# A change to a kernel

A Trainium2 kernel in raw Bass. Each change is traced through the code before it is run; then its result is given, and at the end why.

## The inputs

From the reference program:

~~~python
kernel_name = 'mk_xattn_ffn_d1_seqx_r4_4fec20'
~~~

The reference program's inputs, by name, type and shape:

~~~text
x: float32 [2, 1024, 256]
ctx_1024: float32 [2, 64, 256]
mask_BxS2_bk0: bool [2, 64]
L0_xattn_ln_x_w: float32 [256]
L0_xattn_ln_x_b: float32 [256]
L0_xattn_ln_l_w: float32 [256]
L0_xattn_ln_l_b: float32 [256]
L0_xattn_Wq: float32 [256, 512]
L0_xattn_Wkv: float32 [256, 1024]
L0_xattn_q_scale: float32 [64]
L0_xattn_k_scale: float32 [64]
L0_xattn_Wo: float32 [512, 256]
L0_xattn_ln_o_w: float32 [256]
L0_xattn_ln_o_b: float32 [256]
L0_ffn_router_w: float32 [256, 16]
L0_ffn_expert_bias: float32 [16]
L0_ffn_shared_w1: float32 [1, 256, 1024]
L0_ffn_shared_w2: float32 [1, 256, 1024]
L0_ffn_shared_w3: float32 [1, 1024, 256]
L0_ffn_routed_w1: float32 [16, 256, 256]
L0_ffn_routed_w2: float32 [16, 256, 256]
L0_ffn_routed_w3: float32 [16, 256, 256]
~~~

## The kernel

This version passes the check below. Parts that the changes do not touch are left out, as marked.

~~~python
from contextlib import ExitStack
import concourse.bass as bass
from concourse import mybir
F32 = mybir.dt.float32
F32R = mybir.dt.float32r
I32 = mybir.dt.int32
ACT = mybir.ActivationFunctionType
ALU = mybir.AluOpType
AX = mybir.AxisListType
B, S, D = 2, 1024, 256
M = 64
H, DH = 8, 64
INNER = H * DH
P = 128
DK = D // P
TQ = S // P
TK = TQ + 1
NT = B * TQ
BH = B * H
QC = 512
CH = S // QC
# ... lines 22 to 28 left out
RCOL = 32
RT = P // RCOL
# ... lines 31 to 36 left out
PAIRS = B * H // 2
NCH = PAIRS * CH
BATCH = 3
# ... lines 40 to 43 left out
TURNS = 5
LAST = 3
ADDS = TK - LAST
def wait(eng, sem, value):
    if isinstance(value, int) and value <= 0:
        return
    eng.wait_ge(sem, value)
def build(nc, x, ctx, mask, ln_x_w, ln_x_b, ln_l_w, ln_l_b, wq, wkv, q_scale, k_scale, wo,
          ln_o_w, ln_o_b, router_w, expert_bias, sw1, sw2, sw3, rw1, rw2, rw3, out, dbg=None):
    es = ExitStack()
    def sb(name, shape, dt=F32, stack=es):
        return stack.enter_context(nc.sbuf_tensor(name, shape, dt))
    def sem(name):
        return es.enter_context(nc.semaphore(name))
# ... lines 58 to 60 left out
    ident = sb("ident", [P, P])
# ... lines 62 to 80 left out
    wqkv = sb("wqkv", [P, DK, 3 * INNER], stack=first)
    xin = sb("xin", [P, 2, D], stack=first)
    xn2 = sb("xn2", [P, 2, D], stack=first)
    xT = sb("xT", [P, 2, DK, P], stack=first)
    sq = sb("sq", [P, 2, INNER], stack=first)
    ssq = sb("ssq", [P, 2 * H], stack=first)
# ... lines 87 to 100 left out
    if nc.sbuf_bytes_remaining > first_end:
        early.enter_context(nc.sbuf_tensor("rest_of_first", [P, (nc.sbuf_bytes_remaining - first_end) // 4], F32))
# ... lines 103 to 105 left out
    vn = sb("vn", [P, TK, B, INNER], stack=att)
    k_hi, k_lo, q_hi, q_lo = [], [], [], []
# ... lines 108 to 112 left out
    neg_max = sb("neg_max", [P, S], F32R, att)
    acc = sb("acc", [P, 2, 2, QC], stack=att)
    tail = sb("tail", [P, 2, QC], stack=att)
# ... lines 116 to 119 left out
    zneg = sb("zneg", [P, 2, DH], stack=att)
    maskrow = sb("maskrow", [P, B, M], F32R, att)
    firstrow = sb("firstrow", [P, P], F32R, att)
    ones_r = sb("ones_r", [P, P], F32R, att)
    mx = sb("mx", [P, 2, TQ, CH + 1], stack=att)
    mm = sb("mm", [P, 2, TQ], stack=att)
    own_tile = sb("own_tile", [P, TQ], stack=att)
# ... lines 127 to 137 left out
    if nc.sbuf_bytes_remaining > att_end:
        ffn.enter_context(nc.sbuf_tensor("rest_of_att", [P, (nc.sbuf_bytes_remaining - att_end) // 4], F32))
# ... lines 140 to 144 left out
    rt.enter_context(nc.sbuf_tensor("below_consts", [P, CST_AT // 4], F32))
# ... lines 146 to 151 left out
    onehot = [sb(f"onehot{k}", [P, NT, E], stack=rt) for k in range(TOP)]
    logits = sb("logits", [P, RR, B * P], stack=rt)
    score = sb("score", [P, NT, E], stack=rt)
    sel = sb("sel", [P, NT, E], stack=rt)
    work = [sb(f"work{k}", [P, NT, E], stack=rt) for k in range(2)]
    best = sb("best", [P, NT], stack=rt)
# ... lines 158 to 170 left out
    posf = sb("posf", [P, NT], stack=rt)
    rt_bytes = below_bytes - nc.sbuf_bytes_remaining
    PER_E = 4 * DK * 2 * HID
# ... lines 174 to 178 left out
    bank = [es.enter_context(nc.psum_tensor(f"bank{i}", [P, 512], F32)) for i in range(8)]
    ident_made, ln_loaded, w_loaded = sem("ident_made"), sem("ln_weights_loaded"), sem("projections_loaded")
    consts_loaded, consts_made, masks_made = sem("consts_loaded"), sem("consts_made"), sem("masks_made")
    xs_zeroed = sem("xs_zeroed")
    x_loaded, var_ready, rs_ready = sem("x_loaded"), sem("var_ready"), sem("rs_ready")
    xnorm_ready, xt_turned, xT_ready = sem("xnorm_ready"), sem("xt_turned"), sem("xT_ready")
    q_made, k_made, v_made = sem("q_made"), sem("k_made"), sem("v_made")
    sq_ready, ssq_ready, nrm_ready = sem("sq_ready"), sem("ssq_ready"), sem("nrm_ready")
    q_used, k_used, v_used = sem("q_used"), sem("k_used"), sem("v_used")
    ring_made, ring_used, hi_ready = sem("ring_made"), sem("ring_used"), sem("hi_ready")
    neg_ready, neg_row = sem("neg_ready"), sem("neg_row")
# ... lines 190 to 205 left out
    slot_turned, slotT_ready, w_placed, rh_made = (sem("slot_turned"), sem("slotT_ready"), sem("w_placed"),
                                                   sem("rh_made"))
    rsil_ready, rg_ready, ry_made, yo_ready = sem("rsil_ready"), sem("rg_ready"), sem("ry_made"), sem("yo_ready")
    yo_stored = [sem(f"yo_stored{i}") for i in range(2)]
# ... lines 210 to 220 stand in the diff
        for c in range(4):
            body(c, 0, c)
        with eng.Fori(1, NS // 4) as i:
            for c in range(4):
# ... lines 225 to 253 stand in the diff
                ring_put("sum", 2 * i - 1)
    ring_put("sum", NCH - 1)
    def ring_freed(n):
        return sum(key[0] != "sum" for key in ring_order[:n])
    def ring_kept(n):
        return sum(key[0] == "sum" for key in ring_order[:max(n, 0)])
# ... lines 260 to 265 stand in the diff
    EARLY = FIRST
    COUNT_AT = TQ - FIRST + 4
    def beside(n):
        t = FIRST + n
        return t if n >= 0 and t < TQ else None
    def y_bank(t):
        if t < EARLY:
            return ring_bank(ring_at[("sum", NCH - 3 + t)])
        return bank[2] if t == EARLY else bank[6]
    def turn_bank(t):
        return y_bank(t) if t < EARLY else bank[7]
    block = es.enter_context(nc.Block())
    @block.sync
    def _(sp):
        c = consts_loaded
        def load_x(t, kind):
            wait(sp, xnorm_ready, t)
            for b in range(B):
                if kind == "latent":
                    sp.dma_start(xin[:, b, :], x[b, bass.ds(t * P, P), :]).then_inc(x_loaded, 16)
                else:
                    for r in range(P // M):
                        sp.dma_start(xin[r * M:(r + 1) * M, b, :], ctx[b, :, :]).then_inc(x_loaded, 16)
        load_x(0, "latent")
        for k in range(DK):
            sp.dma_start(wqkv[:, k, 0:INNER], wq[k * P:(k + 1) * P, :]).then_inc(w_loaded, 16)
            sp.dma_start(wqkv[:, k, INNER:], wkv[k * P:(k + 1) * P, :]).then_inc(w_loaded, 16)
        for r in range(2):
            sp.dma_start(qks[r * DH:(r + 1) * DH, 0:1], q_scale.rearrange("(p a) -> p a", a=1)).then_inc(c, 16)
            sp.dma_start(qks[r * DH:(r + 1) * DH, 1:2], k_scale.rearrange("(p a) -> p a", a=1)).then_inc(c, 16)
        for b in range(B):
            sp.dma_start(mask_i[:, b:b + 1], mask[b, :].rearrange("(m a) -> m a", a=1)).then_inc(c, 16)
        for r in (0, DH):
            sp.dma_start(maskrow_i[r:r + 1, :, :], mask.rearrange("(a b) m -> a b m", a=1)).then_inc(c, 16)
        sp.dma_start(ebias[:, :], expert_bias.rearrange("(a d) -> a d", a=1).to_broadcast([P, E])).then_inc(c, 16)
        sp.dma_start(wr[:, :, 0:E], router_w.rearrange("(k p) e -> p k e", p=P)).then_inc(c, 16)
        with sp.Fori(1, TQ) as t:
            load_x(t, "latent")
        load_x(TQ, "context")
# ... lines 305 to 307 left out
        for w, src in enumerate((sw1, sw2)):
            sp.dma_start(w12s[:, :, w, :], src[0].rearrange("(k p) h -> p k h", p=P)).then_inc(w12s_loaded, 16)
        def spread_sums(m):
            sp.wait_ge(sum_kept, m + 1)
            wait(sp, rec_ready, m)
            for rows in (LOW, HIGH):
                sp.dma_start(spread[rows, :], rec[rows.start:rows.start + 1, m % 2, :]
                             .rearrange("a (p c) -> a p c", c=2 * QC // P)).then_inc(sum_spread, 16)
        def repeat_rec(m):
# ... lines 317 to 319 left out
            for h, rows in enumerate((LOW, HIGH)):
                sp.dma_start(rec[rows, m % 2, :], rec_dram[m % 2:m % 2 + 1, h * QC:(h + 1) * QC].to_broadcast([DH, QC]))\
# ... lines 322 to 325 left out
        sp.wait_ge(scores_made, 2 * SLOTS * (PAIRS - 1))
        sp.dma_start(wo_sb[:, :, :], wo.rearrange("(k p) d -> p k d", p=P)).then_inc(c_loaded, 16)
        sp.dma_start(lno[:, 0, :], ln_o_w.rearrange("(a d) -> a d", a=1).to_broadcast([P, D])).then_inc(c_loaded, 16)
        sp.dma_start(lno[:, 1, :], ln_o_b.rearrange("(a d) -> a d", a=1).to_broadcast([P, D])).then_inc(c_loaded, 16)
        def load_res(t):
            wait(sp, xres_used, t - 1)
# ... lines 332 to 362 left out
        sp.wait_ge(scattered, 16 * NT * TOP)
        def slot(s, i, c):
            if inside(s + 3):
                wait(sp, slot_turned, s)
# ... lines 367 to 380 left out
        sp.wait_ge(out_stored, 16 * NT)
    @block.gpsimd
    def _(pool):
# ... lines 384 to 392 left out
        def deviations(made, count, ready, twice=False):
            pool.wait_ge(made, count)
# ... lines 395 to 408 left out
        def stage_a(t):
            deviations(var_ready, t + 2, rs_ready, not (isinstance(t, int) and t == TQ - 1))
# ... lines 411 to 436 left out
        for m in range(NCH):
# ... lines 438 to 442 left out
            if m >= 2:
                pool.wait_ge(ring_made, ring_at[("sum", m - 2)] + 1)
            pool.wait_ge(probs_ready, 2 * (n + 2))
            g.tensor_tensor(acc[:, m % 2, :, :], prob[:, n % PROBS, :, :], prob[:, (n + 1) % PROBS, :, :],
                            ALU.add).then_inc(summed, 1)
            for kt in range(2, ADDS):
                pool.wait_ge(probs_ready, 2 * (n + kt + 1))
                pool.wait_ge(summed, ADDS * m + kt - 1)
                g.tensor_tensor(acc[:, m % 2, :, :], acc[:, m % 2, :, :], prob[:, (n + kt) % PROBS, :, :],
# ... lines 452 to 456 left out
            g.tensor_tensor(acc[:, m % 2, :, :], acc[:, m % 2, :, :], tail[:, :, :], ALU.add).then_inc(summed, 1)
# ... lines 458 to 473 left out
        for n in range(NT):
# ... lines 475 to 479 left out
        for n in range(NT):
            wait(pool, combined, n - NGAT + 1)
# ... lines 482 to 486 left out
    def _(pe):
        mm_ = nc.tensor.matmul
        pe.wait_ge(ident_made, 1)
        def turn_x(t):
# ... lines 491 to 522 stand in the diff
            if u >= RING:
                wait(pe, ring_used, ring_freed(u + 1 - RING))
                wait(pe, sum_kept, ring_kept(u + 1 - RING))
            return ring_bank(u)
# ... lines 527 to 532 stand in the diff
            for a in range(n):
                last = nc.tensor.transpose(dst[:, a * P:(a + 1) * P], src[:, first + a, b, cols], ident[:, :])
            last.then_inc(ring_made, 1)
# ... lines 536 to 565 stand in the diff
            p = i % 2
            c, kt = divmod(s, TK)
            n = SLOTS * i + s
            keys, queries = slice(kt * P, (kt + 1) * P), slice(c * QC, (c + 1) * QC)
            two = bank[2 * (n % 2)], bank[2 * (n % 2) + 1]
# ... lines 571 to 584 stand in the diff
        def weigh(n):
            m, kt = divmod(n, TK)
# ... lines 587 to 592 stand in the diff
                else:
                    wait(pe, o_kept, m)
            for h, rows in enumerate((LOW, HIGH)):
                last = mm_(bank[O_BANK][rows, :], vn[:, kt, b, (2 * j + h) * DH:(2 * j + h + 1) * DH],
                           prob[:, n % PROBS, h, :], start=(kt == 0), stop=(kt == TK - 1))
            last.then_inc(pv_done, 1)
        def total(m):
            dst = ring_slot("sum", m)
            pe.wait_ge(summed, ADDS * (m + 1))
# ... lines 602 to 611 stand in the diff
                pe.wait_ge(o_ready, NCH - 1)
                pe.wait_ge(sum_kept, NCH - 2)
            if t == TQ // 2:
                pe.wait_ge(o_ready, NCH)
            if t > EARLY:
                pe.wait_ge(y_used, t)
            for c in range(B):
                for j in range(4):
                    last = mm_(y_bank(t)[:, c * D:(c + 1) * D], on[:, t, c, j * P:(j + 1) * P], wo_sb[:, j, :],
                               start=(c == 0 and j == 0), stop=(j == 3), skip_group_check=True)
            last.then_inc(y_made, 1)
        def stage_b(i):
# ... lines 624 to 639 stand in the diff
                        weigh(n)
                if f == PHASES:
                    total(2 * i)
                if f == 0 and i:
                    total(2 * i - 1)
                if not more and f > PHASES:
                    project_o(f - PHASES - 1)
        for i in range(PAIRS):
            stage_b(i)
        for a in range(BATCH):
            weigh(SLOTS * PAIRS - BATCH + a)
        project_o(EARLY)
        total(NCH - 1)
        def turn_xf(t):
# ... lines 654 to 658 left out
            for c in range(B):
                for k in range(DK):
                    last = nc.tensor.transpose(turn_bank(t)[:, (c * DK + k) * P:(c * DK + k + 1) * P],
                                               xf[:, 2 * t + c, k * P:(k + 1) * P], ident[:, :])
            last.then_inc(xf_turned, 1)
        def route():
            pe.wait_ge(xf_moved, TQ)
            pe.wait_ge(y_used, TQ)
            for r in range(RR):
                for k in range(DK):
                    for i in range(RT):
                        t = RT * r + i
                        last = mm_(bank[6][i * RCOL:(i + 1) * RCOL, r * B * P:(r + 1) * B * P], wr[:, k, :],
                                   xfT[:, k, 2 * t * P:(2 * t + 2) * P], start=(k == 0), stop=(k == DK - 1),
                                   skip_group_check=True)
            last.then_inc(logits_made, 1)
        def turn_logits():
            pe.wait_ge(logits_ready, 1)
            for r in range(RR):
                for c in range(B):
                    j = B * r + c
                    last = nc.tensor.transpose(bank[7][:, j * P:(j + 1) * P], logits[:, r, c * P:(c + 1) * P],
                                               ident[:, :])
# ... lines 682 to 684 left out
        def count_tokens():
# ... lines 686 to 688 left out
            mm_(bank[6][:, 0:E], upper[:, :], taken[:, :], start=True, stop=True)
            mm_(bank[7][:, 0:E], allones[:, :], taken[:, :], start=True, stop=True).then_inc(counts_made, 1)
        def hidden(g, u):
            n = SU * g + u
            wait(pe, hid_ready, n - 1)
            for w in range(2):
                for k in range(DK):
                    last = mm_(bank[2 * (u % 2) + w][:, :], w12s[:, k, w, u * P:(u + 1) * P],
                               xfT[:, k, bass.ds(g * GR, GR)], start=(k == 0), stop=(k == DK - 1))
            last.then_inc(hid_made, 1)
        def down(g, u, beside_pair=None):
# ... lines 700 to 704 left out
            if u == 0:
                wait(pe, ysh_added, g)
# ... lines 707 to 713 left out
        def shared(g):
            pe.wait_ge(xf_moved, 2 * g + 2)
            for u in range(SU):
# ... lines 717 to 721 left out
                if now is not None and now <= EARLY:
# ... lines 723 to 728 left out
                if now is not None:
# ... lines 730 to 738 left out
        def turn_slot(s, i, c):
            pe.wait_ge(slot_loaded[c % 4], 16 * (i + c // 4 + 1))
            for k in range(DK):
                last = nc.tensor.transpose(bank[c % 2][:, k * P:(k + 1) * P], xsl[:, c % 4, k * P:(k + 1) * P],
                                           ident[:, :])
            last.then_inc(slot_turned, 1)
        def slot_hidden(s, p):
            pe.wait_ge(slotT_ready, s + 1)
            pe.wait_ge(w_placed, s + 1)
            wait(pe, rg_ready, s - 1)
            for j in range(2 * HID // P):
                for k in range(DK):
                    last = mm_(bank[2 + p][:, j * P:(j + 1) * P], w_slot[:, p, k, j * P:(j + 1) * P], xsT[:, p, k, :],
                               start=(k == 0), stop=(k == DK - 1))
            last.then_inc(rh_made, 1)
        def slot_down(s, p):
            e = nc.tensor.value_load(exps[0:1, bass.ds(s, 1)], min_val=0, max_val=E - 1)
            pe.wait_ge(rg_ready, s + 1)
            wait(pe, yo_ready, s - 1)
            for k in range(HID // P):
                last = mm_(bank[6 + p][:, 0:D], rgT[:, p, k * P:(k + 1) * P], w3r[:, e, k, :],
# ... lines 760 to 773 left out
    def _(act):
        a = nc.scalar.activation
        for kind, vecs in enumerate(((ln_l_w, ln_l_b), (ln_x_w, ln_x_b))):
            for i, vec in enumerate(vecs):
                for k in range(DK):
                    act.dma_start(lnw[:, kind, i, k:k + 1],
# ... lines 780 to 832 stand in the diff
            n = SLOTS * i + s
            kt = s % TK
            old = n - PROBS
            wait(act, pv_done, old + 1)
# ... lines 837 to 842 left out
            bias = maskf[:, i // (PAIRS // B):i // (PAIRS // B) + 1] if kt == TK - 1 else zero[:, :]
            for h in range(2):
                act.wait_ge(scores_made, 2 * n + h + 1)
                a(prob[:, n % PROBS, h, :], bank[2 * (n % 2) + h][:, :], ACT.Exp, bias=bias).then_inc(probs_ready, 1)
        def keep_sum(m):
            u = ring_at[("sum", m)]
            act.wait_ge(ring_made, u + 1)
            wait(act, o_ready, m - 1)
            a(rec[:, m % 2, :], ring_bank(u)[:, :], ACT.Copy).then_inc(sum_kept, 1)
# ... lines 852 to 868 stand in the diff
        for i in range(PAIRS):
            stage_b(i)
        def copy_xfT(t):
            act.wait_ge(xf_turned, t + 1)
            src = turn_bank(t)[:, :].rearrange("p (c k n) -> p k c n", c=B, k=DK)
            dst = xfT[:, :, 2 * t * P:(2 * t + 2) * P].rearrange("p k (c n) -> p k c n", c=B)
            a(dst, src, ACT.Copy).then_inc(xf_moved, 1)
        def copy_logits():
            act.wait_ge(logits_made, 1)
            a(logits[:, :, :], bank[6][:, :].rearrange("p (r n) -> p r n", r=RR), ACT.Copy).then_inc(logits_ready, 1)
        def make_scores():
            act.wait_ge(logits_turned, 1)
            for r in range(RR):
                src = bank[7][:, B * r * P:B * (r + 1) * P].rearrange("p (c i e) -> p i c e", c=B, e=RCOL)
                dst = score[:, RT * B * r:RT * B * (r + 1), :].rearrange("p (i c) e -> p i c e", c=B)
                last = a(dst, src[:, :, :, 0:E], ACT.Sigmoid)
# ... lines 885 to 887 left out
        def shared(g):
            for u in range(SU):
# ... lines 890 to 895 left out
                wait(act, hid_ready, n - 1)
                a(sil[:, u % 2, :], bank[2 * (u % 2)][:, :], ACT.Silu).then_inc(sil_ready, 1)
                if beside(n - 1) is not None:
# ... lines 899 to 901 left out
        def copy_slotT(s, p):
            act.wait_ge(slot_turned, s + 1)
            a(xsT[:, p, :, :], bank[p][:, 0:D].rearrange("p (k n) -> p k n", k=DK), ACT.Copy).then_inc(slotT_ready, 1)
        def slot_silu(s, p):
            act.wait_ge(rh_made, s + 1)
            wait(act, rg_ready, s - 1)
            a(sil[:, p, 0:HID], bank[2 + p][:, 0:HID], ACT.Silu).then_inc(rsil_ready, 1)
        def copy_result(s, p, before):
            act.wait_ge(ry_made, s + 1)
            wait(act, yo_stored[p], 16 * before)
            a(yo[:, p, :], bank[6 + p][:, 0:D], ACT.Copy).then_inc(yo_ready, 1)
# ... lines 913 to 924 left out
    def _(dve):
        v = nc.vector
        def variances(src, ready):
            for c in range(B):
                v.bn_stats(st[:, c, :], src(c))
            v.drain()
            for c in range(B):
                last = v.bn_aggr(mv[:, c, :], st[:, c, :])
            last.then_inc(ready, 1)
            v.drain()
        def normalise(dst, src, done):
# ... lines 936 to 945 stand in the diff
            dve.wait_ge(nrm_ready, n + 1)
            v.tensor_scalar(rnr[:, :], nrm[:, :], L2_EPS, None, ALU.max)
            v.drain()
            v.reciprocal(rnr[:, :], rnr[:, :])
# ... lines 950 to 956 stand in the diff
        dve.wait_ge(x_loaded, 32)
# ... lines 958 to 994 stand in the diff
        def reduce_round(i, r):
# ... lines 996 to 1024 stand in the diff
            wait(dve, summed, ADDS * m)
            v.tensor_tensor(tail[:, :, :], prob[:, n % PROBS, :, :], prob[:, (n + 1) % PROBS, :, :], ALU.add)
            v.drain()
            dve.wait_ge(probs_ready, 2 * (n + LAST))
            v.tensor_tensor(tail[:, :, :], tail[:, :, :], prob[:, (n + 2) % PROBS, :, :], ALU.add).then_inc(tail_ready, 1)
        def divide(m):
            i, c = divmod(m, CH)
            b, j = divmod(i, PAIRS // B)
            if m >= NCH - 2:
                u = ring_at[("sum", m)]
                dve.wait_ge(ring_made, u + 1)
                v.reciprocal(rec[:, m % 2, :], ring_bank(u)[:, :])
                v.drain()
                dve.wait_ge(pv_done, TK * (m + 1))
                o = bank[O_BANK][:, :]
# ... lines 1040 to 1042 left out
                o = o_raw[:, m % 2, :]
            v.tensor_tensor(on[:, 4 * c:4 * c + 4, b, j * P:(j + 1) * P], o.rearrange("p (t q) -> p t q", q=P),
                            rec[:, m % 2, :].rearrange("p (t q) -> p t q", q=P), ALU.mult).then_inc(o_ready, 1)
        def invert_sums(m):
# ... lines 1047 to 1057 stand in the diff
                if f == 0:
                    keep_neg(i)
                    if i:
# ... lines 1061 to 1072 stand in the diff
                    if f == first + 1 and 0 <= m < NCH - 2:
                        invert_sums(m)
                    if f == first + 2 and 0 <= m < NCH - 2:
                        divide(m)
            if more:
                negate(i + 1)
        for i in range(PAIRS):
# ... lines 1080 to 1082 left out
        def product(g, u):
            n = SU * g + u
            dve.wait_ge(sil_ready, n + 1)
            v.tensor_tensor(gsh[:, u % 2, :], sil[:, u % 2, :], bank[2 * (u % 2) + 1][:, :], ALU.mult).then_inc(hid_ready, 1)
        def add_shared(g):
            dve.wait_ge(ysh_made, g + 1)
            for j in range(2):
                rows = x2[:, 4 * g + 2 * j:4 * g + 2 * j + 2, :]
                last = v.tensor_tensor(rows, bank[4 + j][:, :].rearrange("p (c d) -> p c d", c=2), rows, ALU.add)
            last.then_inc(ysh_added, 1)
            v.drain()
        def stage_c(t):
            y = lambda c: y_bank(t)[:, c * D:(c + 1) * D]
            dve.wait_ge(y_made, t + 1)
            variances(y, cvar_ready)
            for c in range(B):
                last = v.scalar_tensor_tensor(yn[:, c, :], y(c), mv[:, c, 0:1], lno[:, 0, :], ALU.subtract, ALU.mult)
# ... lines 1100 to 1103 left out
            for c in range(B):
                last = v.scalar_tensor_tensor(x2[:, 2 * t + c, :], yn[:, c, :], rs[:, c, :], xres[:, t % 2, c, :],
                                              ALU.mult, ALU.add)
# ... lines 1107 to 1125 left out
        while beside(hid) is not None:
# ... lines 1127 to 1155 left out
        v.tensor_reduce(taken[:, :], work[0][:, :, :].rearrange("p n e -> p e n"), AX.X, ALU.add).then_inc(taken_ready, 1)
# ... lines 1157 to 1159 left out
        src, step = 1, 1
        while step < NT:
# ... lines 1162 to 1164 left out
            src, step = 1 - src, 2 * step
        before = work[src]
# ... lines 1167 to 1178 left out
        src, step = 0, 1
        while step < E:
# ... lines 1181 to 1183 left out
            src, step = 1 - src, 2 * step
# ... lines 1185 to 1224 left out
        def slot_product(s, p):
            dve.wait_ge(rsil_ready, s + 1)
            wait(dve, ry_made, s - 1)
            v.tensor_tensor(rgT[:, p, :], sil[:, p, 0:HID], bank[2 + p][:, HID:], ALU.mult).then_inc(rg_ready, 1)
# ... lines 1229 to 1246 left out
        done = 0
# ... lines 1248 to 1279 left out
~~~

## The check

Each version is built for the chip and then run in the instruction-level simulator with its race detector on. The run must end, and the outputs must be finite and agree with the reference within bounds. A version can fail by a data race, a semaphore race, a deadlock, NaN or inf, wrong values, a read of memory that it has not written, or a refusal by the build. The simulator fills memory that was never written with NaN and refuses most reads of bytes that still belong to an earlier tile. The race detector takes semaphore waits and drains, with what follows from them, as order. Queue order serves between TensorE's matmuls and transposes, except in the row-tile case below; on another engine it does not order a compute instruction's write after an earlier compute instruction's read, whatever the distance. It also counts as data races, when nothing orders them, two engines on one PSUM bank and 32-partition quadrant, reads included; two matmuls from different row tiles of one tiling mode into one bank and quadrant; and two Pool instructions in which different Q7 cores both read or both write the same 16 partitions, the cores being counted from each operand's start partition. A wait on an engine's compute instruction covers its earlier compute instructions. Most reads of SBUF or PSUM bytes last written under another tensor's name are refused, padding included.

## Change 1, to the kernel above

~~~diff
--- before.py
+++ after.py
@@ -210,11 +210,6 @@
     gathered = [sem(f"gathered{i}") for i in range(NGAT)]
     combined, out_stored = sem("combined"), sem("out_stored")
     NC_CONST = 10
-    def pair_loop(eng, body, n):
-        body(0)
-        with eng.Fori(1, n - 1) as t:
-            body(t)
-        body(n - 1)
     def inside(s):
         return not isinstance(s, int) or 0 <= s < NS
     def slot_loop(eng, body):
@@ -225,29 +220,64 @@
                 body(4 * i + c, i, c)
         for s in range(NS // 4 * 4, NS + 1):
             body(s, s // 4, s % 4)
-    ROUNDS = {1: (None, None, 0, 1), 2: (2, 3, 4, 5), 3: (6, 7, 8, 9), 4: (10, 11, 12, 13), 5: (14, 15, 16, None)}
-    NROUND = CH * TQ + 1
-    TURN_AT = {0: (0, 1), 1: (2, 3, 4)}
-    K_LEFT, K_RIGHT, Q_LEFT, Q_RIGHT, K_CTX = range(TURNS)
+    MASKED_ROUND = CH * TQ
+    K_LEFT, Q_LEFT, K_RIGHT, K_CTX, Q_RIGHT = range(TURNS)
+    TURN_AT = {0: (K_LEFT, Q_LEFT), 1: (K_RIGHT, K_CTX, Q_RIGHT)}
+    ROUNDS = {1: ((), (0,), (1,), (2,)), 2: ((3,), (4,), (5,), (6,)), 3: ((7,), (8,), (9,), (10,)),
+              4: ((11,), (12,), (13,), (14,)), 5: ((15,), (16,), (), ())}
+    HALF = TQ // CH
+    LATE_MASKED = MASKED_ROUND + 1
+    LATE_NEG = 2
+    FIRST_TURNS = {0: ((0, Q_RIGHT),), 1: ((1, K_LEFT), (1, Q_LEFT)), 2: ((1, K_RIGHT), (1, K_CTX), (1, Q_RIGHT))}
+    FIRST_ROUNDS = {0: (((0, 8),), ((0, 9),), ((0, 10),), ((0, 11),)),
+                    1: (((0, 12),), ((0, 13),), ((0, 14),), ((0, 15),)),
+                    2: (((0, LATE_MASKED),), (), ((1, 0),), ((1, 1),)),
+                    3: (((1, 2), (1, 3)), ((1, 4),), ((1, 5),), ((1, 6),)),
+                    4: (((1, 7), (1, 8)), ((1, 9),), ((1, 10),), ((1, 11),)),
+                    5: (((1, 12), (1, 13)), ((1, 14),), ((1, 15),), ((1, 16),))}
+    def phase_turns(i, f):
+        if i == 0:
+            return FIRST_TURNS.get(f, ())
+        return [(i + 1, g) for g in TURN_AT.get(f, ())] if i + 1 < PAIRS else []
+    def phase_rounds(i, f):
+        if i == 0:
+            return FIRST_ROUNDS[f]
+        if i + 1 == PAIRS:
+            return [()] * (BATCH + 1)
+        return [[(i + 1, r) for r in place] for place in ROUNDS.get(f, ((),) * (BATCH + 1))]
+    def masked_tiles(i, r):
+        if i == 0:
+            return {MASKED_ROUND: (0, HALF), LATE_MASKED: (HALF, TQ)}.get(r)
+        return (0, TQ) if r == MASKED_ROUND else None
+    def turn_cols(g):
+        if g == K_CTX:
+            return slice(S, S + P)
+        return slice(0, QC) if g in (K_LEFT, Q_LEFT) else slice(QC, S)
     ring_at, ring_order = {}, []
     def ring_put(*key):
         ring_at[key] = len(ring_order)
         ring_order.append(key)
     def ring_rounds(i, numbers):
         for r in numbers:
-            if r is not None:
-                ring_put("piece", i, r, 0)
-                ring_put("piece", i, r, 1)
-    for g in range(TURNS):
-        ring_put("turn", 0, g)
-    ring_rounds(0, range(NROUND))
+            ring_put("piece", i, r, 0)
+            ring_put("piece", i, r, 1)
+    ring_put("turn", 0, K_LEFT)
+    ring_put("turn", 0, Q_LEFT)
+    ring_rounds(0, (0, 2))
+    ring_put("turn", 0, K_RIGHT)
+    ring_rounds(0, (4, 6))
+    ring_put("turn", 0, K_CTX)
+    ring_rounds(0, (1, 3, 5, 7, MASKED_ROUND))
     for i in range(PAIRS):
         ring_put("neg", i)
         for f in range(CH * PHASES):
-            if i + 1 < PAIRS:
-                for g in TURN_AT.get(f, ()):
-                    ring_put("turn", i + 1, g)
-                ring_rounds(i + 1, ROUNDS.get(f, ()))
+            for turn in phase_turns(i, f):
+                ring_put("turn", *turn)
+            for a, place in enumerate(phase_rounds(i, f)):
+                if i == 0 and f == LATE_NEG and a == 1:
+                    ring_put("late_neg", 0)
+                for j, r in place:
+                    ring_rounds(j, (r,))
             if f == PHASES:
                 ring_put("sum", 2 * i)
             if f == 0 and i:
@@ -260,6 +290,23 @@
     def ring_bank(u):
         return bank[4 + u % RING]
     O_BANK = 7
+    X_BANK = 0
+    QKV_BANK = ((2, 3, 7), (1, 6))
+    CTX_BANK = ((None, 3, 7), (None, 2, 0))
+    LATE_BANKS = (1, 7, 0)
+    def late_bank(t):
+        return bank[LATE_BANKS[t % len(LATE_BANKS)]]
+    def qk_bank(n, c, i):
+        return bank[(QKV_BANK if n < NT else CTX_BANK)[c][i]]
+    def xT_of(n, c):
+        if n < NT and c == 1:
+            t = n // B
+            return acc[:, t // 4, t // 2 % 2, t % 2 * D:(t % 2 + 1) * D].rearrange("p (k n) -> p k n", k=DK)
+        return xT[:, c, :, :]
+    def sq_of(c, i):
+        return (sq, tail)[c][:, i, :]
+    def late_count(t):
+        return TQ + B + t + 1
     LOW, HIGH = slice(0, DH), slice(DH, P)
     GB = NG - 1
     FIRST = 2
@@ -491,32 +538,32 @@
             pe.wait_ge(xnorm_ready, t + 1)
             for c in range(B):
                 for k in range(DK):
-                    last = nc.tensor.transpose(bank[c][:, k * P:(k + 1) * P], xn2[:, c, k * P:(k + 1) * P], ident[:, :])
+                    last = nc.tensor.transpose(bank[X_BANK][:, c * D + k * P:c * D + (k + 1) * P],
+                                               xn2[:, c, k * P:(k + 1) * P], ident[:, :])
                 last.then_inc(xt_turned, 1)
-        def project(n, c, j):
-            made, used = ((q_made, q_used), (k_made, k_used), (v_made, v_used))[j]
+        def project(dst, n, c, j):
             pe.wait_ge(xT_ready, n + 1)
-            wait(pe, used, n - 1)
             for k in range(DK):
-                last = mm_(bank[2 + 3 * c + j][:, :], xT[:, c, k, :], wqkv[:, k, j * INNER:(j + 1) * INNER],
+                last = mm_(dst[:, :], xT_of(n, c)[:, k, :], wqkv[:, k, j * INNER:(j + 1) * INNER],
                            start=(k == 0), stop=(k == DK - 1))
-            last.then_inc(made, 1)
+            last.then_inc((q_made, k_made, v_made)[j], 1)
+        def project_tile(n, c, j):
+            wait(pe, *((q_used, n - 1), (k_used, n - 1), (v_used, n // B))[j])
+            project(bank[QKV_BANK[c][j]], n, c, j)
+        def project_late(t):
+            if t:
+                pe.wait_ge(v_used, late_count(t) - len(LATE_BANKS))
+            else:
+                pe.wait_ge(q_used, NT)
+            project(late_bank(t), B * t + 1, 1, 2)
         turn_x(0)
-        def stage_a(t):
+        pe.wait_ge(w_loaded, 16 * 2 * DK)
+        for t in range(TQ):
             for j in range(3):
-                project(2 * t, 0, j)
-            for j in range(2):
-                project(2 * t + 1, 1, j)
+                project_tile(2 * t, 0, j)
+            project_tile(2 * t + 1, 1, 0)
             turn_x(t + 1)
-            project(2 * t + 1, 1, 2)
-        pe.wait_ge(w_loaded, 16 * 2 * DK)
-        pair_loop(pe, stage_a, TQ)
-        for c in range(B):
-            for j in (1, 2):
-                project(NT + c, c, j)
-        pe.wait_ge(q_used, NT)
-        pe.wait_ge(k_used, NT + B)
-        pe.wait_ge(v_used, NT + B)
+            project_tile(2 * t + 1, 1, 1)
         pe.wait_ge(masks_made, 1)
         def ring_slot(*key):
             u = ring_at[key]
@@ -527,6 +574,8 @@
         def turn_heads(i, g):
             b, j = divmod(i, PAIRS // B)
             cols = slice(j * P, (j + 1) * P)
+            if g == K_CTX and b == 1 and j == 0:
+                pe.wait_ge(k_used, NT + B)
             src, first, n = {K_LEFT: (kn, 0, 4), K_RIGHT: (kn, 4, 4), K_CTX: (kn, TQ, 1),
                              Q_LEFT: (on, 0, 4), Q_RIGHT: (on, 4, 4)}[g]
             dst = ring_slot("turn", i, g)
@@ -536,30 +585,38 @@
         def piece_round(i, r):
             p, b = i % 2, i // (PAIRS // B)
             two = [ring_slot("piece", i, r, h) for h in range(2)]
-            if r < CH * TQ:
+            if masked_tiles(i, r) is None:
                 t, c = divmod(r, CH)
                 if r == 0:
                     pe.wait_ge(ring_used, ring_freed(ring_at[("turn", i, Q_LEFT)] + 1))
+                if r == 1:
+                    pe.wait_ge(ring_used, ring_freed(ring_at[("turn", i, K_RIGHT)] + 1))
                 if t == TQ // 2 and c == 0:
                     pe.wait_ge(ring_used, ring_freed(ring_at[("turn", i, Q_RIGHT)] + 1))
                 for h, rows in enumerate((LOW, HIGH)):
                     mm_(two[h][:, :], q_hi[p][rows, t * P:(t + 1) * P], k_hi[p][rows, c * QC:(c + 1) * QC],
                         start=True, stop=True).then_inc(ring_made, 1)
             else:
-                pe.wait_ge(ring_used, ring_freed(ring_at[("turn", i, K_CTX)] + 1))
+                t0, t1 = masked_tiles(i, r)
+                pe.wait_ge(ring_used, ring_freed(ring_at[("turn", i, K_CTX if t1 <= TQ // 2 else Q_RIGHT)] + 1))
                 for h, rows in enumerate((LOW, HIGH)):
-                    mm_(two[h][:, :].rearrange("p (t m) -> p t m", m=M), firstrow[rows, :],
-                        maskrow[rows, b, :].unsqueeze(1).to_broadcast([DH, TQ, M]),
+                    mm_(two[h][:, 0:(t1 - t0) * M].rearrange("p (t m) -> p t m", m=M), firstrow[rows, :],
+                        maskrow[rows, b, :].unsqueeze(1).to_broadcast([DH, t1 - t0, M]),
                         start=True, stop=False, skip_group_check=True)
-                for t in range(TQ):
+                for t in range(t0, t1):
                     for h, rows in enumerate((LOW, HIGH)):
-                        last = mm_(two[h][:, t * M:(t + 1) * M], q_hi[p][rows, t * P:(t + 1) * P],
-                                   k_hi[p][rows, S:S + M], start=False, stop=(t == TQ - 1), skip_group_check=True)
-                        if t == TQ - 1:
+                        last = mm_(two[h][:, (t - t0) * M:(t - t0 + 1) * M], q_hi[p][rows, t * P:(t + 1) * P],
+                                   k_hi[p][rows, S:S + M], start=False, stop=(t == t1 - 1), skip_group_check=True)
+                        if t == t1 - 1:
                             last.then_inc(ring_made, 1)
         def turn_neg(i):
             dst = ring_slot("neg", i)
-            pe.wait_ge(neg_ready, i + 1)
+            pe.wait_ge(neg_ready, i + 2 if i else 1)
+            nc.tensor.transpose(dst[:, 0:P], zneg[:, :, :].rearrange("p a d -> p (a d)"), ident[:, :])\
+                .then_inc(ring_made, 1)
+        def turn_late_neg():
+            dst = ring_slot("late_neg", 0)
+            pe.wait_ge(neg_ready, 2)
             nc.tensor.transpose(dst[:, 0:P], zneg[:, :, :].rearrange("p a d -> p (a d)"), ident[:, :])\
                 .then_inc(ring_made, 1)
         def score_slot(i, s):
@@ -571,14 +628,20 @@
             wait(pe, probs_ready, 2 * (n - 1))
             if s == 0:
                 pe.wait_ge(ring_used, ring_freed(ring_at[("turn", i, K_CTX)] + 1))
+            if n == 0:
+                pe.wait_ge(v_used, late_count(TQ - 2))
+            if n == 1:
+                pe.wait_ge(k_used, NT + B)
             for lhs, rhs in ((k_hi[p], q_hi[p]), (k_hi[p], q_lo[p]), (k_lo[p], q_hi[p])):
                 for h, rows in enumerate((LOW, HIGH)):
                     mm_(two[h][:, :], lhs[rows, keys], rhs[rows, queries], start=(lhs is k_hi[p] and rhs is q_hi[p]),
                         stop=False)
-            if s == 0:
-                pe.wait_ge(neg_row, i + 1)
+            if s == 0 and i:
+                pe.wait_ge(neg_row, i)
+            if s == 0 and i == 0:
+                pe.wait_ge(ring_used, ring_freed(ring_at[("neg", 0)] + 1))
             if s == TK:
-                pe.wait_ge(ring_used, ring_freed(ring_at[("neg", i)] + 1))
+                pe.wait_ge(ring_used, ring_freed(ring_at[("neg", i) if i else ("late_neg", 0)] + 1))
             for h, rows in enumerate((LOW, HIGH)):
                 mm_(two[h][:, :], ones_r[rows, :], neg_max[rows, queries], start=False, stop=True)\
                     .then_inc(scores_made, 1)
@@ -587,6 +650,8 @@
             i = m // CH
             b, j = divmod(i, PAIRS // B)
             pe.wait_ge(probs_ready, 2 * (n + 1))
+            if n == 0:
+                pe.wait_ge(v_used, late_count(TQ - 1))
             if kt == 0:
                 if m == NCH - 1:
                     pe.wait_ge(o_ready, m)
@@ -602,10 +667,36 @@
             for h, rows in enumerate((LOW, HIGH)):
                 last = mm_(dst[rows, :], ones_r[:, 0:DH].bitcast(F32), acc[:, m % 2, h, :], start=True, stop=True)
             last.then_inc(ring_made, 1)
-        for g in range(TURNS):
-            turn_heads(0, g)
-        for r in range(NROUND):
-            piece_round(0, r)
+        pe.wait_ge(q_used, NT - 1)
+        pe.wait_ge(k_used, NT - 1)
+        turn_heads(0, K_LEFT)
+        turn_heads(0, Q_LEFT)
+        project(bank[CTX_BANK[0][1]], NT, 0, 1)
+        pe.wait_ge(v_used, TQ)
+        project(bank[CTX_BANK[0][2]], NT, 0, 2)
+        pe.wait_ge(k_used, NT)
+        piece_round(0, 0)
+        project(bank[CTX_BANK[1][1]], NT + 1, 1, 1)
+        piece_round(0, 2)
+        turn_heads(0, K_RIGHT)
+        project(bank[CTX_BANK[1][2]], NT + 1, 1, 2)
+        piece_round(0, 4)
+        project_late(0)
+        piece_round(0, 6)
+        project_late(1)
+        pe.wait_ge(k_used, NT + 1)
+        turn_heads(0, K_CTX)
+        piece_round(0, 1)
+        project_late(2)
+        piece_round(0, 3)
+        project_late(3)
+        piece_round(0, 5)
+        project_late(4)
+        piece_round(0, 7)
+        project_late(5)
+        piece_round(0, MASKED_ROUND)
+        project_late(6)
+        project_late(7)
         def project_o(t):
             if t == 0:
                 pe.wait_ge(c_loaded, 48)
@@ -624,16 +715,17 @@
             more = i + 1 < PAIRS
             turn_neg(i)
             for f in range(CH * PHASES):
-                rounds = ROUNDS.get(f, (None,) * 4) if more else (None,) * 4
-                if more:
-                    for g in TURN_AT.get(f, ()):
-                        turn_heads(i + 1, g)
-                if rounds[0] is not None:
-                    piece_round(i + 1, rounds[0])
+                for turn in phase_turns(i, f):
+                    turn_heads(*turn)
+                places = phase_rounds(i, f)
+                for one in places[0]:
+                    piece_round(*one)
                 for a in range(BATCH):
                     score_slot(i, BATCH * f + a)
-                    if rounds[a + 1] is not None:
-                        piece_round(i + 1, rounds[a + 1])
+                    if i == 0 and f == LATE_NEG and a == 0:
+                        turn_late_neg()
+                    for one in places[a + 1]:
+                        piece_round(*one)
                 for a in range(BATCH):
                     n = SLOTS * i + BATCH * (f - 1) + a
                     if n >= 0:
@@ -780,53 +872,48 @@
                                   vec[k * P:(k + 1) * P].rearrange("(p a) -> p a", a=1)).then_inc(ln_loaded, 16)
         def affine(n, c, kind):
             act.wait_ge(xt_turned, n + 1)
-            wait(act, v_made, n - 1)
+            if c == 0:
+                wait(act, v_made, n // B)
             for k in range(DK):
-                last = a(xT[:, c, k, :], bank[c][:, k * P:(k + 1) * P], ACT.Identity,
+                last = a(xT_of(n, c)[:, k, :], bank[X_BANK][:, c * D + k * P:c * D + (k + 1) * P], ACT.Identity,
                          scale=lnw[:, kind, 0, k:k + 1], bias=lnw[:, kind, 1, k:k + 1])
             last.then_inc(xT_ready, 1)
         def square(n, c, i):
-            wait(act, ssq_ready, n)
+            wait(act, ssq_ready, n - 1)
             act.wait_ge((q_made, k_made)[i], n + 1)
-            a(sq[:, i, :], bank[2 + 3 * c + i][:, :], ACT.Square).then_inc(sq_ready, 1)
-        def keep_v(t, n, c):
-            act.wait_ge(v_made, n + 1)
-            a(vn[:, t, c, :], bank[4 + 3 * c][:, :], ACT.Copy).then_inc(v_used, 1)
+            a(sq_of(c, i), qk_bank(n, c, i)[:, :], ACT.Square).then_inc(sq_ready, 1)
+        def keep_v(t, c, src, count):
+            act.wait_ge(v_made, count)
+            a(vn[:, t, c, :], src[:, :], ACT.Copy).then_inc(v_used, 1)
+        def keep_late(t):
+            keep_v(t, 1, late_bank(t), late_count(t))
         def lengths(n):
             act.wait_ge(ssq_ready, n + 1)
             a(nrm[:, :], ssq[:, :], ACT.Sqrt).then_inc(nrm_ready, 1)
         act.wait_ge(ln_loaded, 16 * 4 * DK)
         for c in range(B):
             affine(c, c, 0)
-        def stage_a(t):
-            last = isinstance(t, int) and t == TQ - 1
-            if not (isinstance(t, int) and t == 0):
+        for t in range(TQ):
+            if t:
                 lengths(2 * t - 1)
             square(2 * t, 0, 0)
             square(2 * t, 0, 1)
-            keep_v(t, 2 * t, 0)
+            keep_v(t, 0, bank[QKV_BANK[0][2]], t + 1)
             lengths(2 * t)
             square(2 * t + 1, 1, 0)
+            for c in range(B):
+                affine(2 * t + 2 + c, c, 1 if t == TQ - 1 else 0)
             square(2 * t + 1, 1, 1)
-            for c in range(B):
-                affine(2 * t + 2 + c, c, 1 if last else 0)
-            keep_v(t, 2 * t + 1, 1)
-        pair_loop(act, stage_a, TQ)
-        lengths(NT - 1)
-        for c in range(B):
-            square(NT + c, c, 1)
-            keep_v(TQ, NT + c, c)
-            lengths(NT + c)
         act.wait_ge(masks_made, 1)
         def round_heads(i, g):
             p = i % 2
             u = ring_at[("turn", i, g)]
             act.wait_ge(ring_made, u + 1)
             if g in (Q_LEFT, Q_RIGHT):
-                cols = slice((g - Q_LEFT) * QC, (g - Q_LEFT + 1) * QC)
+                cols = turn_cols(g)
                 last = a(q_hi[p][:, cols], ring_bank(u)[:, :], ACT.Copy, scale=qks[:, 0:1])
             else:
-                cols = slice(S, S + P) if g == K_CTX else slice(g * QC, (g + 1) * QC)
+                cols = turn_cols(g)
                 last = a(k_hi[p][:, cols], ring_bank(u)[:, 0:cols.stop - cols.start], ACT.Copy, scale=qks[:, 1:2])
             last.then_inc(hi_ready, 1)
         def exponentials(i, s):
@@ -852,17 +939,32 @@
         def keep_o(m):
             act.wait_ge(pv_done, TK * (m + 1))
             a(o_raw[:, m % 2, :], bank[O_BANK][:, :], ACT.Copy).then_inc(o_kept, 1)
-        for g in range(TURNS):
-            round_heads(0, g)
+        round_heads(0, K_LEFT)
+        round_heads(0, Q_LEFT)
+        lengths(NT - 1)
+        square(NT, 0, 1)
+        keep_v(TQ, 0, bank[CTX_BANK[0][2]], TQ + 1)
+        square(NT + 1, 1, 1)
+        lengths(NT)
+        round_heads(0, K_RIGHT)
+        keep_v(TQ, 1, bank[CTX_BANK[1][2]], TQ + 2)
+        keep_late(0)
+        lengths(NT + 1)
+        keep_late(1)
+        round_heads(0, K_CTX)
+        keep_late(2)
+        keep_late(3)
+        for t in range(4, TQ):
+            keep_late(t)
         def stage_b(i):
             for s in range(SLOTS):
                 f, a_ = divmod(s, BATCH)
                 m = 2 * i - 1 if f == 1 else 2 * i if f == PHASES + 1 and i + 1 < PAIRS else -1
                 if a_ == 0 and m >= 0:
                     keep_sum(m)
-                if a_ == 0 and i + 1 < PAIRS:
-                    for g in TURN_AT.get(f, ()):
-                        round_heads(i + 1, g)
+                if a_ == 0:
+                    for turn in phase_turns(i, f):
+                        round_heads(*turn)
                 exponentials(i, s)
                 if a_ == 0 and m >= 0:
                     keep_o(m)
@@ -936,10 +1038,10 @@
             for c in range(B):
                 last = v.tensor_scalar(dst(c), src(c), mv[:, c, 0:1], rs[:, c, :], ALU.subtract, ALU.mult)
             last.then_inc(done, 1)
-        def sum_squares(n, latent, sq_at):
+        def sum_squares(n, c, latent, sq_at):
             for j, i in enumerate((0, 1) if latent else (1,)):
                 dve.wait_ge(sq_ready, sq_at + j + 1)
-                last = v.tensor_reduce(ssq[:, i * H:(i + 1) * H], sq[:, i, :].rearrange("p (h d) -> p h d", d=DH),
+                last = v.tensor_reduce(ssq[:, i * H:(i + 1) * H], sq_of(c, i).rearrange("p (h d) -> p h d", d=DH),
                                        AX.X, ALU.add)
             last.then_inc(ssq_ready, 1)
         def divide_qk(t, n, c, latent):
@@ -950,7 +1052,7 @@
             v.drain()
             for i, used, dst in ((0, q_used, on), (1, k_used, kn)) if latent else ((1, k_used, kn),):
                 rows = dst[:, t, c, :].rearrange("p (h d) -> p h d", d=DH)
-                v.tensor_tensor(rows, bank[2 + 3 * c + i][:, :].rearrange("p (h d) -> p h d", d=DH),
+                v.tensor_tensor(rows, qk_bank(n, c, i)[:, :].rearrange("p (h d) -> p h d", d=DH),
                                 rnr[:, i * H:(i + 1) * H].unsqueeze(2).to_broadcast([P, H, DH]),
                                 ALU.mult).then_inc(used, 1)
         xin_, xn2_ = (lambda c: xin[:, c, :]), (lambda c: xn2[:, c, :])
@@ -958,37 +1060,28 @@
         variances(xin_, var_ready)
         dve.wait_ge(rs_ready, 1)
         normalise(xn2_, xin_, xnorm_ready)
-        def stage_a(t):
-            begun = not (isinstance(t, int) and t == 0)
-            context = isinstance(t, int) and t == TQ - 1
-            if begun:
-                sum_squares(2 * t - 1, True, 2 * (2 * t - 1))
-            dve.wait_ge(x_loaded, 32 * (t + 2) + (32 if context else 0))
+        for t in range(TQ):
+            dve.wait_ge(x_loaded, 32 * (t + 2) + (32 if t == TQ - 1 else 0))
             variances(xin_, var_ready)
-            if begun:
-                divide_qk(t - 1, 2 * t - 1, 1, True)
-            sum_squares(2 * t, True, 2 * (2 * t))
+            if t:
+                sum_squares(2 * t - 1, 1, True, 2 * (2 * t - 1))
             dve.wait_ge(rs_ready, t + 2)
             dve.wait_ge(xt_turned, 2 * t + 2)
             normalise(xn2_, xin_, xnorm_ready)
+            if t:
+                divide_qk(t - 1, 2 * t - 1, 1, True)
+            sum_squares(2 * t, 0, True, 2 * (2 * t))
             divide_qk(t, 2 * t, 0, True)
-        pair_loop(dve, stage_a, TQ)
-        sum_squares(NT - 1, True, 2 * (NT - 1))
-        divide_qk(TQ - 1, NT - 1, 1, True)
-        for c in range(B):
-            sum_squares(NT + c, False, 2 * NT + c)
-            divide_qk(TQ, NT + c, c, False)
-        v.drain()
         dve.wait_ge(masks_made, 1)
         def split_heads(i, g):
             p = i % 2
             u = ring_at[("turn", i, g)]
             dve.wait_ge(hi_ready, TURNS * i + g + 1)
             if g in (Q_LEFT, Q_RIGHT):
-                cols = slice((g - Q_LEFT) * QC, (g - Q_LEFT + 1) * QC)
+                cols = turn_cols(g)
                 hi, lo, scale = q_hi[p], q_lo[p], qks[:, 0:1]
             else:
-                cols = slice(S, S + P) if g == K_CTX else slice(g * QC, (g + 1) * QC)
+                cols = turn_cols(g)
                 hi, lo, scale = k_hi[p], k_lo[p], qks[:, 1:2]
             v.scalar_tensor_tensor(lo[:, cols], ring_bank(u)[:, 0:cols.stop - cols.start], scale, hi[:, cols],
                                    ALU.mult, ALU.subtract).then_inc(ring_used, 1)
@@ -996,29 +1089,39 @@
             for h in range(2):
                 u = ring_at[("piece", i, r, h)]
                 dve.wait_ge(ring_made, u + 1)
-                if r < CH * TQ:
+                if masked_tiles(i, r) is None:
                     t, c = divmod(r, CH)
                     v.tensor_reduce(mx[:, h, t, c:c + 1], ring_bank(u)[:, :], AX.X, ALU.max).then_inc(ring_used, 1)
                 else:
-                    v.tensor_reduce(mx[:, h, :, CH], ring_bank(u)[:, :].rearrange("p (t m) -> p t m", m=M), AX.X,
-                                    ALU.max).then_inc(ring_used, 1)
-        def negate(i):
-            v.drain()
-            v.tensor_reduce(mm[:, :, :], mx[:, :, :, :], AX.X, ALU.max)
+                    t0, t1 = masked_tiles(i, r)
+                    v.tensor_reduce(mx[:, h, t0:t1, CH], ring_bank(u)[:, 0:(t1 - t0) * M]
+                                    .rearrange("p (t m) -> p t m", m=M), AX.X, ALU.max).then_inc(ring_used, 1)
+        def negate(i, t0=0, t1=TQ):
+            v.drain()
+            v.tensor_reduce(mm[:, :, t0:t1], mx[:, :, t0:t1, :], AX.X, ALU.max)
             v.drain()
             if i:
-                dve.wait_ge(ring_made, ring_at[("neg", i - 1)] + 1)
-            v.tensor_scalar(zneg[:, :, 0:TQ], mm[:, :, :], -1.0, None, ALU.mult).then_inc(neg_ready, 1)
+                dve.wait_ge(ring_made, ring_at[("neg", i - 1) if i > 1 else ("late_neg", 0)] + 1)
+            v.tensor_scalar(zneg[:, :, t0:t1], mm[:, :, t0:t1], -1.0, None, ALU.mult).then_inc(neg_ready, 1)
+        def spread_neg(u, z, done):
+            n = TQ // CH
+            v.tensor_tensor(neg_max[:, z * QC:(z + 1) * QC].rearrange("p (t c) -> p t c", c=P),
+                            ring_bank(u)[:, 0:P].unsqueeze(1).to_broadcast([P, n, P]),
+                            own_tile[:, z * n:(z + 1) * n].unsqueeze(2).to_broadcast([P, n, P]),
+                            ALU.mult).then_inc(done, 1)
         def keep_neg(i):
             u = ring_at[("neg", i)]
             dve.wait_ge(ring_made, u + 1)
             wait(dve, scores_made, 2 * SLOTS * i)
-            for z, done in enumerate((neg_row, ring_used)):
-                n = TQ // CH
-                v.tensor_tensor(neg_max[:, z * QC:(z + 1) * QC].rearrange("p (t c) -> p t c", c=P),
-                                ring_bank(u)[:, 0:P].unsqueeze(1).to_broadcast([P, n, P]),
-                                own_tile[:, z * n:(z + 1) * n].unsqueeze(2).to_broadcast([P, n, P]),
-                                ALU.mult).then_inc(done, 1)
+            if i == 0:
+                spread_neg(u, 0, ring_used)
+            else:
+                spread_neg(u, 0, neg_row)
+                spread_neg(u, 1, ring_used)
+        def keep_late_neg():
+            u = ring_at[("late_neg", 0)]
+            dve.wait_ge(ring_made, u + 1)
+            spread_neg(u, 1, ring_used)
         def add_tail(m):
             n = TK * m + ADDS
             dve.wait_ge(probs_ready, 2 * (n + 2))
@@ -1047,11 +1150,26 @@
             dve.wait_ge(sum_spread, 32 * (m + 1))
             wait(dve, rec_stored, 16 * m)
             v.reciprocal(spread_rec[:, :], spread[:, :]).then_inc(rec_ready, 1)
-        for g in range(TURNS):
-            split_heads(0, g)
-        for r in range(NROUND):
-            reduce_round(0, r)
-        negate(0)
+        sum_squares(NT - 1, 1, True, 2 * (NT - 1))
+        split_heads(0, K_LEFT)
+        split_heads(0, Q_LEFT)
+        divide_qk(TQ - 1, NT - 1, 1, True)
+        reduce_round(0, 0)
+        sum_squares(NT, 0, False, 2 * NT)
+        reduce_round(0, 2)
+        divide_qk(TQ, NT, 0, False)
+        split_heads(0, K_RIGHT)
+        reduce_round(0, 4)
+        sum_squares(NT + 1, 1, False, 2 * NT + 1)
+        reduce_round(0, 6)
+        divide_qk(TQ, NT + 1, 1, False)
+        split_heads(0, K_CTX)
+        reduce_round(0, 1)
+        reduce_round(0, 3)
+        reduce_round(0, 5)
+        reduce_round(0, 7)
+        reduce_round(0, MASKED_ROUND)
+        negate(0, 0, HALF)
         def stage_b(i):
             more = i + 1 < PAIRS
             for f in range(CH * PHASES):
@@ -1061,12 +1179,14 @@
                         add_tail(2 * i - 1)
                 if f == PHASES:
                     add_tail(2 * i)
-                if more:
-                    for g in TURN_AT.get(f, ()):
-                        split_heads(i + 1, g)
-                    for r in ROUNDS.get(f, ()):
-                        if r is not None:
-                            reduce_round(i + 1, r)
+                for turn in phase_turns(i, f):
+                    split_heads(*turn)
+                for a, place in enumerate(phase_rounds(i, f)):
+                    if i == 0 and f == LATE_NEG and a == 1:
+                        negate(0, HALF, TQ)
+                        keep_late_neg()
+                    for one in place:
+                        reduce_round(*one)
                 if f == PHASES and not more:
                     divide(2 * i)
                 for m, first in ((2 * i - 1, 0), (2 * i, PHASES)):
~~~

### Trace

1. Hunks, with TQ=8, NT=16, TURNS=5, RING=3 (ring banks 4 to 6, `O_BANK = 7`; the RING line is left out).
- `pair_loop` goes; stage A becomes Python loops.
- Turn numbering and ring order are new; pair 0 is split, with a `late_neg` slot.
- Banks: x turns in 0; batch 0 q,k,v in 2,3,7; batch 1 q,k in 1,6; context in 3,7 and 2,0; late v in 1,7,0.
- Batch 1 `xT` moves into `acc`, batch 1 squares into `tail`.
- TensorE, ScalarE and VectorE prologues interleave; waits on `q_used`, `k_used`, `v_used`, `neg_ready`, `neg_row`, `ssq_ready` change.

2. Bank 0 now holds both batches' turns. `turn_x` increments `xt_turned` after each `c`. `affine(0, 0, 0)` waits `xt_turned >= n + 1` = 1 and reads `bank[0][:, 0:256]` on all 128 partitions. Meanwhile TensorE issues the c=1 transposes into `bank[0][:, 256:512]`, with no wait between c=0 and c=1. Is the ScalarE read ordered against those writes? ScalarE's waits before it are `ln_loaded >= 128`, `xt_turned >= 1` and `wait(act, v_made, 0)`, which is skipped. The value 1 covers only the c=0 transposes. TensorE's c=1 transposes wait on nothing from ScalarE: `xnorm_ready >= 1` comes from VectorE before any `affine`. The old code put c=0 and c=1 in `bank[0]` and `bank[1]`, so the question did not arise.

3. The Trainium skill, "PSUM — Partial Sum Buffer", states that two engines on one bank and quadrant collide even at disjoint columns, and that guarding goes by bank and quadrant, not by address. The check counts the same pair as a data race. Both accesses span all four quadrants of bank 0. Could another chain order them? `ln_loaded` comes from DMAs that ScalarE issues itself at the start; they depend on nothing from TensorE. The first line of `turn_x` (line 490 to 491) is `pe.wait_ge(xnorm_ready, t + 1)` and the hunk prints the whole body. No chain links the c=1 transposes to `affine(0, 0, 0)` in either direction. The pair is unordered in the first tile.

4. Later trips. At t=0 of the ScalarE loop, `affine(2, 0, 0)` waits `xt_turned >= 3` and `v_made >= 1`. `xt_turned` 3 is c=0 of `turn_x(1)`; c=1 gives 4. `v_made` 1 is `project_tile(0, 0, 2)`, issued before `turn_x(1)`. The preceding `square(1, 1, 0)` waits `q_made >= 2`, also before `turn_x(1)`. At t=3, `affine(8, 0, 0)` waits 9 where 10 is needed; at t=7, `affine(16, 0, 1)` waits 17 where 18 is needed. The conflict repeats on all nine tiles.

5. Overwrite of bank 0 by the next turn. `turn_x(t + 1)` follows `project_tile(2t + 1, 1, 0)`, which waits `xT_ready >= 2t + 2`: both `affine` reads of tile t are complete. For t=0 the value is 2, for t=7 it is 16. This direction is closed by that wait.

6. `xT[:, 0]` rewritten by `affine(2t + 2, 0)`: the wait is `v_made >= t + 1`, and in stage A only batch 0 increments `v_made`, once a trip, after its q and k matmuls. Closed. Batch 1 slices of `acc`: t=0 gives `acc[:, 0, 0, 0:256]`, t=3 gives `acc[:, 0, 1, 256:512]`, t=7 gives `acc[:, 1, 1, 256:512]`; eight distinct slices of 256 columns, each written by `affine` under the name `acc` before its `project`. Whether the `att` stack's `acc` and `tail` share bytes with tensors of the `first` stack depends on lines 87 to 112, most of which are left out.

7. `xT[:, 1]` is now written only by `affine(17, 1, 1)`, and read by `project(..., NT + 1, 1, j)` after `xT_ready >= 18`. Sound.

8. `square` now waits `ssq_ready >= n - 1`. `square(2, 0, 0)` rewrites `sq` and needs `sum_squares(0)`, which is `ssq_ready` 1 = n − 1. `square(3, 1, 0)` rewrites `tail` and needs `sum_squares(1)`, value 2. With two buffers the count is right. `ssq` rewrite: `sum_squares(1)` must follow `lengths(0)`; VectorE's `divide_qk(0, 0, ...)` waits `nrm_ready >= 1` first. `sum_squares(2)` follows `divide_qk(0, 1, ...)`, which waits `nrm_ready >= 2`. Both hold.

9. `nrm` rewrite: `lengths(1)` waits `ssq_ready >= 2`, from `sum_squares(1)`, issued after `divide_qk(0, 0)` on VectorE; a wait on an engine's compute instruction covers its earlier compute instructions. In the prologue, `sum_squares(16)` follows `divide_qk(7, 15)` and `sum_squares(17)` follows `divide_qk(8, 16)`, so `lengths(16)` and `lengths(17)` are covered likewise.

10. Prologue banks. Ring slots u=0,1 are banks 4,5, unused in stage A. `piece_round(0, 0)` takes u=2, bank 6, last read by `divide_qk(7, 15)`; `pe.wait_ge(k_used, NT)` = 16 precedes it. Context k in bank 3 needs `k_used >= 15`, waited. Bank 7 needs `v_used >= 8`, waited. Bank 2 needs `q_used >= 15`, waited. Bank 0 for context v of batch 1 follows `xT_ready >= 18`. `project_late(0)` into bank 1 waits `q_used >= 16`. `late_count(t)` = 11 + t: late 1 into bank 7 waits 9 (the context `keep_v`), late 2 into bank 0 waits 10, late 3 into bank 1 waits 11 (`keep_late(0)`), late 7 waits 15 (`keep_late(4)`). The `v_made` order 9, 10, 11 to 18 matches ScalarE's counts.

11. First score slots. n=0 writes banks 0,1; their last late users are t=5 and t=6, and the wait is `late_count(6)` = 17. n=1 writes banks 2,3 after `k_used >= 18`. `weigh(0)` writes bank 7 after `v_used >= 18`. Pool's first write of `acc` waits `probs_ready >= 4`, which follows score matmuls issued after `project_late(7)`. These close.

12. `hi_ready` counts: `TURNS * i + g + 1` needs ScalarE's order to be g = 0,1,2,3,4. The prologue gives K_LEFT, Q_LEFT, K_RIGHT, K_CTX; phase 0 gives Q_RIGHT; pair 1 gives 0,1 then 2,3,4. In order. `neg_ready`: 1 from `negate(0, 0, 4)`, 2 from the late half, i + 2 for pair i. `neg_row` is incremented from i=1, waited at i. `zneg` rewritten by `negate(0, HALF, TQ)` follows `keep_neg(0)`, which waits on the neg transpose. `turn_neg(0)` reads `zneg[:, :, 4:8]` before any `negate` writes it; whether the Pool setup zeroes those columns is in lines left out. That read would come long after step 2.

13. Weighing. The bank 0 conflict of steps 2 to 4 rests on printed lines only, is unordered on every schedule, and occurs at the first tile, before any prologue or `zneg` matter. The unseen points of steps 6 and 12 are only possible. A refusal by the build would come earlier, but no printed operand breaks an engine rule: the transposes write fp32 within one bank, and `acc` slices are fp32 like `xT`. The forecast is a data race: ScalarE reading `bank[0][:, 0:256]` while TensorE writes `bank[0][:, 256:512]`.

Verdict before the run: it fails with a data race (chance of passing: 5 in 100).

### Result

The version failed with a data race.

~~~text
PsumBankConflict: PSUM bank conflict (core 0): Activation READ(bank0) and the earlier PE WRITE(bank0) both use PSUM bank 0, partitions 0-31, and nothing orders them: the earlier instruction is PE instruction #4 and engine Activation is only synchronized with PE instructions through #2.
Prior Instruction I-1200 :  PE Matmult out=[dt.float32@bank0_set+384:[[512, 128], [1, 128]]] in=[dt.float32@ident_set:[[128, 128], [1, 128]], dt.float32@xn2_set+384:[[512, 128], [1, 128]]] start_tensor_calc=True stop_tensor_calc=True is_transpose=True tile_size=(128, 128) tile_position=(0, 0)  update:S[xt_turned]++1
Current Instruction I-5424 : ACT Activation wait:S[xt_turned]>=1 out=[dt.float32@xT_set:[[512, 128], [1, 128]]] in=[dt.float32@bank0_set:[[512, 128], [1, 128]], dt.float32@lnw_set+2:[[8, 128], [1, 1]], dt.float32@lnw_set:[[8, 128], [1, 1]], 0] func=ActivationFunctionType.Identity 
~~~

## Trying a fix

Steps 2 to 4 found this fault: Activation waited `xt_turned` >= 1, which covers PE only through #2, while PE #4 writes `bank0` at offset 384 for c=1. `affine` must wait for both batches' turns, 2t + 2, on every tile.

~~~diff
--- before.py
+++ after.py
@@ -872,5 +872,5 @@
                                   vec[k * P:(k + 1) * P].rearrange("(p a) -> p a", a=1)).then_inc(ln_loaded, 16)
         def affine(n, c, kind):
-            act.wait_ge(xt_turned, n + 1)
+            act.wait_ge(xt_turned, n - c + B)
             if c == 0:
                 wait(act, v_made, n // B)
~~~

With n = 2t + c the wait becomes 2t + 2, so both halves of bank 0 are written before either read; the last tile asks for 18, which `turn_x(8)` supplies. TensorE's c=1 turns wait for nothing that ScalarE does after c=0, so no new cycle arises. The risk is a hidden second fault: the prologue writes `k_hi` and `q_hi` while late projections still read `wqkv`, and the left-out placement lines decide whether those share bytes. Chance of passing: 72 in 100.

The patched version passed the check.

The run confirms that the wait for both turns removes the reported conflict and that no second fault stops the check; the patched version was not run on a chip. The patch cures the fault and keeps the whole change. It gives up the overlap of the c=0 `affine` with the c=1 transposes. The forecast's doubt about `wqkv` rested on left-out lines, and the simulator raised no objection there.

## Why change 1 failed

The deciding rule is in the Trainium skill, "PSUM — Partial Sum Buffer": two engines that access one bank and quadrant at the same time collide whatever the address, so disjoint columns do not help. The wait `n + 1` also stood in the original kernel, where `bank[c]` gave each batch its own bank.

On a chip (not run), an overlap in time raises `PSUM_COLLISION` (status 1004) and the reader mostly gets wrong data, per that page.

The trace in hindsight. Steps 2, 3 and 4 decided it, and they hold.

Resting on left-out lines: RING=3 in step 1 and the ring banks of step 10; the byte sharing of `acc` and `tail` in step 6; `probs_ready >= 4` in step 11, which takes `n` = 0 unseen; the `zneg` setup in step 12. The trace named no second fault, only the doubts of steps 6 and 12. The patched version keeps those lines unchanged, so the simulator objects to neither; on a chip they are not run.

To carry over. When a change packs two TensorE outputs that had separate PSUM banks into column ranges of one bank, recount each semaphore value that orders a reader on another engine. Every write to that bank in the quadrants it reads, not only the write of the columns it reads, must be ordered against the read: either finished before it, or held until after it.
